# A change to a kernel

A Trainium2 kernel in Tile. Each change is traced through the code before it is run; then its result is given, and at the end why.

## The inputs

From the reference program:

~~~python
kernel_name = 'mk_xattn_ffn_d2_seqx_r4_0f458c'
~~~

The reference program's inputs, by name, type and shape:

~~~text
x: float32 [16, 512, 256]
ctx_1024: float32 [16, 1601, 256]
mask_BxS2_if1: int32 [16, 1601]
L0_xattn_q_w: float32 [256, 256]
L0_xattn_q_b: float32 [256]
L0_xattn_k_w: float32 [256, 256]
L0_xattn_k_b: float32 [256]
L0_xattn_v_w: float32 [256, 256]
L0_xattn_v_b: float32 [256]
L0_xattn_o_w: float32 [256, 256]
L0_xattn_o_b: float32 [256]
L0_ffn_wf: float32 [256, 256]
L0_ffn_uf: float32 [256, 256]
L0_ffn_bf: float32 [256]
L0_ffn_wi: float32 [256, 256]
L0_ffn_ui: float32 [256, 256]
L0_ffn_bi: float32 [256]
L0_ffn_wc: float32 [256, 256]
L0_ffn_uc: float32 [256, 256]
L0_ffn_bc: float32 [256]
L0_ffn_wo: float32 [256, 256]
L0_ffn_uo: float32 [256, 256]
L0_ffn_bo: float32 [256]
L0_ffn_in_c: float32 [256]
L1_xattn_W_q: float32 [256, 256]
L1_xattn_b_q: float32 [256]
L1_xattn_W_k: float32 [256, 256]
L1_xattn_b_k: float32 [256]
L1_xattn_W_v: float32 [256, 256]
L1_xattn_b_v: float32 [256]
L1_xattn_W_o: float32 [256, 256]
L1_xattn_b_o: float32 [256]
L1_ffn_Wg: float32 [8, 256]
L1_ffn_W1: float32 [8, 256, 1024]
L1_ffn_b1: float32 [8, 1024]
L1_ffn_W2: float32 [8, 1024, 256]
L1_ffn_b2: float32 [8, 256]
~~~

## The kernel

This version passes the check below. Parts that the changes do not touch are left out, as marked.

~~~python
import math
from contextlib import ExitStack
from types import SimpleNamespace
import numpy as np
import concourse.bass as bass
import concourse.tile as tile
from concourse import mybir
from concourse._compat import with_exitstack
from concourse.ap import dram_disjoint_views
F32 = mybir.dt.float32
F32R = mybir.dt.float32r
I32 = mybir.dt.int32
AF = mybir.ActivationFunctionType
ALU = mybir.AluOpType
AX = mybir.AxisListType
PSUM = bass.MemoryType.PSUM
DRAM = bass.MemoryType.DRAM
P = 128
D = 256
DS = D + 2
NOWHERE = 1 << 20
H = 16
HD = 16
NG = 4
S = 512
NQ = S // P
SK = 1601
SKP = 1604
NPT = 10
WIN = 64
BW = P + WIN
E = 8
HID = 1024
NEG = -1.0e30
EPS = 1e-5
BQ0, BK0, BV0, BQ1, BK1, BV1, BG, CIN, KROW, QROW, B1 = 0, 4, 8, 10, 12, 14, 16, 22, 24, 25, 26
NCOL = B1 + E * (HID // P)
RO0, RO1, RFO, RB2 = 0, 256, 512, 768
NROW = RB2 + E * D
C_ID, C_UT, C_IOTA = 0, 128, 256
NCST = C_IOTA + E
C_COS, C_SIN, C_BAND, C_CAP = 0, 512, 1024, 1216
NCST0 = C_CAP + BW
def _capacity(tokens):
    return int(round(2 * tokens * 1.05 / E))
@with_exitstack
def tile_kernel(ctx: ExitStack, tc: tile.TileContext, a, out):
    nc = tc.nc
    B = out.shape[0]
    T = B * S
    CAP = _capacity(T)
    NTE = -(-CAP // P)
    CAPP = NTE * P
    const = ctx.enter_context(tc.tile_pool(name="const", bufs=1))
    dram = ctx.enter_context(tc.tile_pool(name="dram", bufs=1, space=DRAM))
    cst = const.tile([P, NCST], F32)
# ... lines 57 to 60 left out
    cols = const.tile([P, NCOL], F32)
    nc.sync.dma_start(out=cols, in_=a["cols"])
    rows = const.tile([1, RB2], F32)
    nc.sync.dma_start(out=rows, in_=a["rows"][:, 0:RB2])
    ones = const.tile([P, P], F32)
    nc.vector.memset(ones, 1.0)
    mhalf = const.tile([P, NQ], F32)
    nc.vector.memset(mhalf, -0.5)
    one_row = ones[0:1, :]
    bg_half = const.tile([P, 4], F32)
    nc.vector.tensor_scalar_mul(bg_half, cols[:, BG : BG + 4], 0.5)
    cu = const.tile([P, NQ, D], F32)
    qscale = const.tile([P, B], F32)
    slots = dram.tile([E * CAPP, DS], F32)
    x1_d = [dram.tile([P, NQ, D], F32, name=f"x1_d{b}") for b in range(B)]
    xnT_d = [dram.tile([P, 2, S], F32, name=f"xnT_d{b}") for b in range(B)]
    x3_d = [dram.tile([P, NQ, D], F32, name=f"x3_d{b}") for b in range(B)]
    def layernorm_stats(pool, x_t, mo, qs):
        for q in qs:
            st = pool.tile([P, 6], F32, name="st")
            nc.vector.bn_stats(st, x_t[:, q, :])
            nc.vector.bn_aggr(mo[:, q, :], st)
    def normalize(pool, o, x_t, mo, engine=nc.gpsimd):
        nc.vector.tensor_scalar_add(mo[:, :, 1], mo[:, :, 1], EPS)
        rs = pool.tile([P, NQ], F32, name="rs")
        nc.gpsimd.tensor_tensor(rs, mo[:, :, 1], mhalf, ALU.pow)
        for q in range(NQ):
            engine.tensor_scalar(
                o[:, q, :], x_t[:, q, :], mo[:, q, 0:1], rs[:, q : q + 1], ALU.subtract, ALU.mult
            )
    def fold_bias(pool, ps, bo, b_v, w_o, b_o):
        bvb = pool.tile([P, 2, P], F32, name="bvb", bufs=1)
# ... lines 93 to 103 left out
    ks_d = [dram.tile([H // 2, P, SKP], F32, name=f"ks_d{i}") for i in range(2)]
    kd_d = [dram.tile([H // 2, P, SKP], F32, name=f"kd_d{i}") for i in range(2)]
    qs_d = [dram.tile([H // 2, P, S], F32, name=f"qs_d{i}") for i in range(2)]
    m_d = dram.tile([B, SKP], F32, name="m_d")
    kept = const.tile([P, 2, -(-SK // P), B // 2], F32)
    rcnt = const.tile([P, B], F32)
    first_weights = [const.tile([P, 2, D], F32, name=f"{n}_w") for n in ("wk1", "wfo", "wq1")]
    wk1, wfo, wq1 = first_weights
    parts = ((0, 402), (402, 402), (804, 400), (1204, 400))
    def stacked(t_d, m, r):
        return t_d[4 * m : 4 * m + 4].rearrange("p (h r d) n -> (p h) r d n", h=2, r=4)[:, r]
    def key_pieces(pool, bank, bufs, pieces=2):
        st = {}
        KN = SKP // pieces
        def split(x, name, n):
            hi = pool.tile([P, n], F32, name=f"{name}hi", bufs=bufs.get(name, 2))
            lo = pool.tile([P, n], F32, name=f"{name}lo", bufs=bufs.get(name, 2))
            nc.vector.tensor_single_scalar(
                hi.bitcast(I32), x.bitcast(I32), -4096, op=ALU.bitwise_and
            )
            nc.gpsimd.tensor_sub(lo, x, hi)
            return hi, lo
        def mask_rows(b):
            st[b, "keep"] = pool.tile([P, SKP], F32, name="keep", bufs=1)
            nc.sync.dma_start(out=st[b, "keep"], in_=m_d[b : b + 1, :].to_broadcast([P, SKP]))
        def load(b, m, i):
            c0, n = parts[i]
            ck = pool.tile([P, 2, bufs.get("ck", S)], F32, name="ck" if "ck" in bufs else "ctxT", bufs=1 if "ck" in bufs else 2)
            nc.sync.dma_start(out=ck[:, :, 0:n], in_=a["ctxT"][b, :, :, c0 : c0 + n])
            st[b, m, i] = ck
        def project(b, m, i):
            c0, n = parts[i]
            ck = st.pop((b, m, i))
            if i == 0:
                st[b, m, "k"] = pool.tile([P, P + SKP], F32, name="kc", bufs=bufs.get("kc", 2))
                nc.gpsimd.memset(st[b, m, "k"][:, 0:P], 0.0)
                st[b, m, "sum"] = pool.tile([P, 4], F32, name="ksum")
# ... lines 141 to 159 left out
        def mean(b, m):
            t = pool.tile([P, 1], F32, name="kmean")
            nc.vector.tensor_reduce(t, st.pop((b, m, "sum")), AX.X, ALU.add, negate=True)
            nc.vector.tensor_mul(t, t, rcnt[:, b : b + 1])
            st[b, m, "mean"] = t
        def part_of(h, o=0):
            return slice(o + h * KN, o + (h + 1) * KN)
        def fill(b, m, h):
            u = pool.tile([P, KN], F32, name="u", bufs=1)
            nc.gpsimd.tensor_scalar(
                u, st[b, "keep"][:, part_of(h)], 1.0, st[b, m, "mean"], ALU.subtract, ALU.mult
            )
            st[b, m, "u"] = u
        def add(b, m, h):
            k = st[b, m, "k"][:, part_of(h, P)]
            nc.vector.scalar_tensor_tensor(
                k, k, cols[:, BK1 + m : BK1 + m + 1], st.pop((b, m, "u")), ALU.add, ALU.add
            )
        def halve(b, m, h):
            st[b, m, h, "halves"] = split(st[b, m, "k"][:, part_of(h, P)], "k", KN)
        def store(b, m, h):
            hi, lo = st.pop((b, m, h, "halves"))
            for r, t in ((0, hi), (2, hi), (1, lo), (3, lo)):
                nc.sync.dma_start(out=stacked(ks_d[b % 2], m, r)[:, :, part_of(h)], in_=t)
        def differ(b, m, h):
            k = st[b, m, "k"]
            u = pool.tile([P, KN], F32, name="u", bufs=1)
            nc.gpsimd.tensor_sub(u, k[:, part_of(h, P)], k[:, part_of(h)])
            st[b, m, "u"] = u
        def halve_d(b, m, h):
            st[b, m, h, "halves"] = split(st.pop((b, m, "u")), "k", KN)
        def store_d(b, m, h):
            hi, lo = st.pop((b, m, h, "halves"))
            for r, t in ((0, hi), (2, hi), (1, lo), (3, lo)):
                nc.sync.dma_start(out=stacked(kd_d[b % 2], m, r)[:, :, part_of(h)], in_=t)
# ... lines 195 to 208 left out
    with ExitStack() as l0:
        wp = l0.enter_context(tc.tile_pool(name="w0", bufs=1))
        pool = l0.enter_context(tc.tile_pool(name="l0", bufs=2))
        psum = l0.enter_context(tc.tile_pool(name="ps0", bufs=1, space=PSUM))
        l0.enter_context(tc.manual_schedule())
        def bank():
            return psum.tile([P, S], F32, name="x", tag="x", bufs=2)
        def weight(name, shape):
            t = wp.tile(shape, F32, name=name)
            nc.sync.dma_start(out=t, in_=a[name])
            return t
        state = {}
        def load_x(b):
            x_t = pool.tile([P, NQ, D], F32, name="x_t")
            nc.sync.dma_start(out=x_t, in_=a["x"][b])
            state[b]["x"] = x_t
        def load(b):
            ctxT = pool.tile([P, 2, S], F32, name="ctxT")
            nc.sync.dma_start(out=ctxT, in_=a["ctxT"][b, :, :, 0:S])
            state[b] = {"ctx": ctxT}
            load_x(b)
# ... lines 230 to 238 left out
        bq_s = wp.tile([P, 4], F32)
        nc.vector.tensor_scalar_mul(bq_s, cols[:, BQ0 : BQ0 + 4], HD**-0.5)
        zero = pool.tile([P, S], F32, name="rot")
        nc.gpsimd.memset(zero, 0.0)
        fill = pool.tile([P, S], F32, name="r")
        nc.vector.tensor_copy(fill, cols[:, QROW : QROW + 1].to_broadcast([P, S]))
        k_d = [dram.tile([NG, P, S], F32, name=f"k_d{i}") for i in range(2)]
        q_d = [dram.tile([NG, P, S], F32, name=f"q_d{i}") for i in range(2)]
        raw_d = [dram.tile([NG, P, S], F32, name=f"raw_d{i}") for i in range(2)]
        rec_d = [dram.tile([H, S], F32, name=f"rec0_d{i}") for i in range(2)]
        nm_d = [dram.tile([HD, P], F32, name=f"nm0_d{i}") for i in range(NG)]
# ... lines 250 to 254 left out
        def load_first_weights():
            for w, name in zip(first_weights, ("wk1", "wfo", "wq1")):
                nc.sync.dma_start(out=w, in_=a[name])
        gates = weight("gates", [P, 6, 2, D])
        uo = weight("uo", [P, 2, D])
        b_out = wp.tile([P, D], F32)
# ... lines 261 to 263 left out
        bo = wp.tile([P, D], F32)
        flat = slots.rearrange("(p r) d -> p (r d)", p=P)
        empty = wp.tile([P, 2, DS], F32)
        nc.gpsimd.memset(empty, 0.0)
        nc.gpsimd.memset(empty[:, :, D + 1 : DS].bitcast(I32), NOWHERE)
        def clear(c):
            nc.sync.dma_start(
                out=flat[:, 2 * c * DS : 2 * (c + 1) * DS],
                in_=empty.rearrange("p r d -> p (r d)"),
            )
        NCH = -(-SK // P)
        n4 = 4 * B
        mask = {}
        def load_masks():
            n = n4
            mask_i = wp.tile([n, SKP // 4], I32)
# ... lines 280 to 282 left out
            by_chunk = wp.tile([nb * NCH, 2, P], I32)
# ... lines 284 to 295 left out
        def count_masks():
            n, mask_i = n4, mask["i"]
            keep = wp.tile([n, SKP // 4], F32)
# ... lines 299 to 301 left out
            count = wp.tile([n, 1], F32)
            nc.vector.tensor_reduce(count, keep, AX.X, ALU.add)
            own = wp.tile([n, B], F32)
# ... lines 305 to 307 left out
            dg = wp.tile([n, B], F32)
            nc.vector.tensor_scalar_mul(dg, own, count)
            mask["dg"] = dg
        def apply_masks():
# ... lines 312 to 318 left out
            none = wp.tile([P, B], F32)
            nc.vector.tensor_scalar(none, qscale, -(HD**0.5), 1.0, ALU.mult, ALU.add)
            kc = wp.tile([nb * NCH, 2, P], F32)
# ... lines 322 to 333 left out
        vts = [[wp.tile([P, 2, H, 32], F32, name=f"v0_{i}{c}") for c in range(2)] for i in range(2)]
# ... lines 335 to 338 left out
        def at(when, fn, *args):
            jobs.append((when, len(jobs), fn, args))
        def stats(b, p):
            if p == 0:
                state[b]["mo"] = pool.tile([P, NQ, 2], F32, name="mo")
            layernorm_stats(pool, state[b]["x"], state[b]["mo"], (2 * p, 2 * p + 1))
        def norm(b, engine=nc.gpsimd):
            x_n = pool.tile([P, NQ, D], F32, name="x_n", bufs=2)
            normalize(pool, x_n, state[b]["x"], state[b].pop("mo"), engine)
            state[b]["x_n"] = x_n
        def add_bias(b):
            x_t = state[b]["x"]
            nc.gpsimd.tensor_add(x_t, x_t, bo[:, None, :].to_broadcast([P, NQ, D]))
        def turn(key, b, k):
            if k == 0:
                state[b][key] = pool.tile([P, 2, S], F32, name=key, bufs=1)
            tp = bank()
            for q in range(NQ):
                nc.tensor.transpose(
                    tp[:, q * P : (q + 1) * P], state[b]["x_n"][:, q, k * P : (k + 1) * P], ident
                )
            nc.scalar.copy(state[b][key][:, k, :], tp)
        def project(b, what, m):
# ... lines 362 to 375 left out
            r = pool.tile([P, S], F32, name="r")
            nc.scalar.activation(r, ps, AF.Identity, bias=bias, scale=mult)
            rot = pool.tile([P, S], F32, name="rot")
# ... lines 379 to 387 left out
        def rope(b, what, m):
            r, rot = state[b].pop(("r", what, m))
            engine = nc.gpsimd if b else nc.vector
            engine.tensor_mul(r, r, cos)
            engine.tensor_mul(rot, rot, sin)
            engine.tensor_add(r, r, rot)
            t_d = (k_d if what == "k" else q_d)[b % 2]
            rows_d = t_d[2 * m : 2 * m + 2].rearrange("g (j s) n -> (g j) s n", s=32)
            for i in range(2):
                nc.sync.dma_start(
                    out=rows_d[:, 8 * i : 8 * i + 8, :], in_=r[64 * i : 64 * i + 64, :]
                )
        def slot(b, g):
            for what, t_d in (("k", k_d), ("q", q_d)):
                t = pool.tile([P, S], F32, name=f"{what}T", bufs=4)
                nc.sync.dma_start(out=t, in_=t_d[b % 2][g])
                state[b][what, g] = t
# ... lines 405 to 421 left out
        def head_tile():
            return psum.tile([P, 2, 256], F32, name="s", tag="s", bufs=5)
        def maxima(b, g, half):
            qT, kT = state[b]["q", g], state[b]["k", g]
            if half == 0:
                state[b]["nm", g] = pool.tile([P, HD], F32, name="nm")
            nm = state[b]["nm", g]
            sc = [head_tile() for j in range(4)]
            for i in range(2):
                q = 2 * half + i
                lo = WIN if q == 0 else 0
                for j in range(4):
                    r0 = 32 * j
# ... lines 435 to 441 left out
            for i in range(2):
                q = 2 * half + i
                lo = WIN if q == 0 else 0
                for j in range(4):
                    tmp = pool.tile([P, BW], F32, name="tmp")
# ... lines 447 to 456 left out
        def shift(b, g):
            ps = bank()
            nc.tensor.matmul(
                ps[0:HD, 0:P], lhsT=state[b].pop(("nm", g)), rhs=ident, start=True, stop=True
            )
            nmT = pool.tile([HD, P], F32, name="nmT")
            nc.scalar.mul(nmT, ps[0:HD, 0:P], -1.0)
            nc.sync.dma_start(out=nm_d[g], in_=nmT)
            nc.sync.dma_start(
                out=state[b]["q", g][HD:P:32, :],
                in_=nm_d[g].rearrange("(j q) p -> j (q p)", j=4),
            )
        def width_of(c):
            return BW if c < NQ - 1 else P
        def scores(b, g, half):
            qT, kT = state[b]["q", g], state[b]["k", g]
# ... lines 473 to 486 left out
            for j in range(4):
                pt = pool.tile([P, 2, BW], F32, name="pt", bufs=10)
                for i, w in ((slice(0, 2), BW),) if half == 0 else ((0, BW), (1, P)):
                    t, c = pt[:, i, 0:w], cap[:, 0:w]
                    if half == 0:
# ... lines 492 to 495 left out
        def values(b, g, half):
            if half == 0:
                state[b]["pv"] = psum.tile([P, S], F32, name="pv", tag="pv", bufs=1)
# ... lines 499 to 512 left out
            if half:
                raw = pool.tile([P, S], F32, name="raw")
                nc.scalar.copy(raw, pv)
                nc.sync.dma_start(out=raw_d[b % 2][g], in_=raw)
        RS = H * S // P
        def recip_a(b):
            den = pool.tile([P, RS], F32, name="den", bufs=1)
            rows_d = raw_d[b % 2].rearrange("g (j s) n -> (g j) s n", s=32)
            nc.sync.dma_start(
                out=den, in_=rows_d[:, HD, :].rearrange("h (r s) -> h r s", s=RS)
            )
            comp = pool.tile([P, 2, S], F32, name="comp", bufs=1)
            for m in range(2):
                nc.sync.dma_start(out=comp[:, m, :], in_=rows_d[8 * m : 8 * m + 8, 0:HD, :])
            state[b]["den"], state[b]["comp"] = den, comp
        def recip_b(b):
# ... lines 529 to 533 left out
            rb = pool.tile([P, 2, S], F32, name="rb", bufs=1)
# ... lines 535 to 539 left out
            state[b]["rb"] = rb
        def divide(b):
            comp, rb = state[b]["comp"], state[b]["rb"]
            for m in range(2):
                nc.gpsimd.tensor_mul(comp[:, m, :], comp[:, m, :], rb[:, m, :])
        def out_proj(b, p):
# ... lines 546 to 557 left out
            po = pool.tile([P, 2 * D], F32, name="po")
# ... lines 559 to 561 left out
        def finish(b):
            nc.sync.dma_start(out=x1_d[b], in_=state[b]["x"])
            norm(b)
        def keep_xT(b):
            nc.sync.dma_start(out=xnT_d[b], in_=state[b]["x1T"])
        def gate(b, n, m):
            o = state[b].setdefault(
                ("o", n), pool.tile([P, 2, S], F32, name=f"gate{n}", bufs=1) if m == 0 else None
# ... lines 570 to 582 left out
            if n < 2:
                bias = bg_half[:, 2 * n + m : 2 * n + m + 1]
            else:
                bias = cols[:, BG + 4 + m : BG + 5 + m]
            nc.scalar.activation(o[:, m, :], ps, AF.Tanh, bias=bias, scale=0.5 if n < 2 else 1.0)
        def step(b, p):
            f, i_, g_ = (state[b]["o", n] for n in range(3))
            c = state["c"]
            if p == 0:
                nc.vector.scalar_tensor_tensor(f, f, 1.0, c, ALU.add, ALU.mult)
                return
            nc.vector.scalar_tensor_tensor(i_, i_, 1.0, g_, ALU.add, ALU.mult)
            nc.gpsimd.tensor_add(f, f, i_)
            c2 = pool.tile([P, 2, S], F32, name="c_t")
            nc.gpsimd.tensor_scalar_mul(c2, f, 0.5)
            state["c"] = c2
            del state[b]
        c_t = pool.tile([P, 2, S], F32, name="c_t")
# ... lines 601 to 606 left out
        for b in range(B):
            s0 = b * T0
            if b:
                at(s0 - 55 if b > 1 else -50, load, b)
            for m in range(2):
                at(s0 - 43 + 2 * m, project, b, "k", m)
                at(s0 - 41 + 3 * m, rope, b, "k", m)
                at(s0 - 39.5 + m, turn, "xT", b, m)
                at(s0 - 35 + 2 * m, project, b, "q", m)
                at(s0 - 33 + 2 * m, rope, b, "q", m)
                at(s0 - 19 + 2 * m, project_v, b, m)
            for p in range(2):
                at(s0 - 51 + 2 * p, stats, b, p)
            at(s0 - 48, norm, b, nc.gpsimd if b else nc.vector)
            for g in range(NG):
                at(s0 - 20 + 8 * g, slot, b, g)
# ... lines 623 to 626 left out
                at(s0 - 8 + 8 * g, shift, b, g)
            s1 = s0 + T0
            last = b == B - 1
            at(s1 + 3, recip_a, b)
            at(s1 + 6, recip_b, b)
            at(s1 + 9.2, load_x, b)
            o = s1 + (10 if last else 13.5)
            at(o, divide, b)
            at(o + 1, add_bias, b)
            for p in range(2):
                at(o + 3.5 + 2 * p, out_proj, b, p)
                at(o + 5.5 + 2 * p, stats, b, p)
            at(o + 8.5, finish, b)
            for k in range(2):
                at(o + 13.5 + k, turn, "x1T", b, k)
            at(o + 16, keep_xT, b)
            o = s1 + (26 if last else 33)
            for n in range(3):
                for m in range(2):
                    at(o + 4 * n + 2 * m, gate, b, n, m)
            for i in range(2):
                at(o + 11 + 2 * i, step, b, i)
# ... lines 649 to 695 left out
    with ExitStack() as l1:
        wp = l1.enter_context(tc.tile_pool(name="w1", bufs=1))
        psum = l1.enter_context(tc.tile_pool(name="ps1", bufs=1, space=PSUM))
        l1.enter_context(tc.manual_schedule())
        def bank():
            return psum.tile([P, S], F32, name="m", tag="m", bufs=3)
        def weight1(name, shape):
            t = wp.tile(shape, F32, name=name)
            nc.sync.dma_start(out=t, in_=a[name])
            return t
# ... lines 706 to 708 left out
        bo = wp.tile([P, D], F32)
        hp = l1.enter_context(tc.tile_pool(name="held", bufs=1))
        pool = l1.enter_context(tc.tile_pool(name="l1", bufs=2))
        VW = HD + 1
        vts = [hp.tile([P, 2, H * VW + 16], F32, name=f"vt{i}") for i in range(7)]
        for t in vts:
            nc.gpsimd.memset(t, 0.0)
        NCH = -(-SK // P)
        PER = NG * NCH
        LEAD = 18
        negmax = hp.tile([P, NQ, P], F32)
        nc.vector.memset(negmax, 0.0)
        shift = hp.tile([P, S], F32)
        tokens = hp.tile([P, B, NQ], I32)
        nc.gpsimd.iota(tokens, pattern=[[S, B], [1, NQ]], base=0, channel_multiplier=NQ)
        seen = hp.tile([P, 2, E], F32)
        nc.vector.memset(seen, 0.0)
        jobs = []
        def at(when, fn, *args):
            jobs.append((when, len(jobs), fn, args))
        def kn_of(c):
            return min(P, SK - c * P)
        state = {b: {} for b in range(B)}
        def load_x(b):
            x_t = pool.tile([P, NQ, D], F32, name="x_t", bufs=1)
            nc.sync.dma_start(out=x_t, in_=x1_d[b])
            xnT = pool.tile([P, 2, S], F32, name="xnT", bufs=1)
            nc.sync.dma_start(out=xnT, in_=xnT_d[b])
            state[b].update(x=x_t, xnT=xnT)
        def hidden(b, p):
# ... lines 739 to 750 left out
            hs = pool.tile([P, 2 * D], F32, name="hs")
# ... lines 752 to 756 left out
        def stats(b, p):
            if p == 0:
                state[b]["mo"] = pool.tile([P, NQ, 2], F32, name="mo")
            layernorm_stats(pool, state[b]["x"], state[b]["mo"], (2 * p, 2 * p + 1))
        def norm(b, x_n):
            normalize(pool, x_n, state[b]["x"], state[b].pop("mo"))
            state[b]["x_n"] = x_n
        def norm2(b):
            x_t = state[b]["x"]
            norm(b, pool.tile([P, NQ, D], F32, name="x_n", bufs=1))
            nc.gpsimd.tensor_add(x_t, x_t, bo[:, None, :].to_broadcast([P, NQ, D]))
        def store_x3(b):
            nc.sync.dma_start(out=x3_d[b], in_=state[b]["x"])
        def turn(key, b, k):
            if k == 0:
                state[b][key] = pool.tile([P, 2, S], F32, name="xT", bufs=1)
            tp = bank()
            for q in range(NQ):
                nc.tensor.transpose(
                    tp[:, q * P : (q + 1) * P], state[b]["x_n"][:, q, k * P : (k + 1) * P], ident
                )
            nc.scalar.copy(state[b][key][:, k, :], tp)
        def project_q(b, m):
# ... lines 780 to 789 left out
            qc = pool.tile([P, S], F32, name="qc", bufs=1)
# ... lines 791 to 794 left out
        def store_q(b, m):
            hi, lo = state[b].pop(("qc", m))
            for r, t in ((0, hi), (1, hi), (2, lo), (3, lo)):
                nc.sync.dma_start(out=stacked(qs_d[b % 2], m, r), in_=t)
        keys = key_pieces(pool, bank, {})
        def load_v(b, p):
            c0 = 2 * p * P
            n = min(2 * P, SKP - c0)
            cv = pool.tile([P, 2, 2 * P], F32, name="cv", bufs=2)
            nc.sync.dma_start(out=cv[:, :, 0:n], in_=a["ctxT"][b, :, :, c0 : c0 + n])
            state[b]["cv", p] = cv
# ... lines 806 to 833 left out
        def load_ks(b, p):
            kst[b, p] = pool.tile([P, SKP], F32R, name="ks", bufs=3)
            nc.sync.dma_start(out=kst[b, p].bitcast(F32), in_=ks_d[b % 2][p])
        def load_qs(b, g):
            qst[b, g] = pool.tile([P, 2, S], F32R, name="qs", bufs=3)
            nc.sync.dma_start(
                out=qst[b, g].bitcast(F32),
                in_=qs_d[b % 2][2 * g : 2 * g + 2].rearrange("h p n -> p h n"),
            )
        def max_pair(b, i):
# ... lines 844 to 846 left out
            if i % 32 == 0:
                pms[b, g] = pool.tile([P, NQ, 4, 4], F32, name="pm")
# ... lines 849 to 864 left out
        def shift_a(b, g):
            nc.vector.tensor_reduce(
                negmax[:, :, 0:P:32], pms.pop((b, g)), AX.X, ALU.max, negate=True
            )
        def shift_b(b, g):
            ps = bank()
            for q in range(NQ):
                nc.tensor.matmul(
                    ps[:, q * P : (q + 1) * P],
                    lhsT=negmax[:, q, :],
                    rhs=ident,
                    start=True,
                    stop=True,
                )
            nc.scalar.copy(shift, ps)
        kds = {}
        runs = ((0, 3), (3, 6), (6, 9), (9, 11), (11, NCH))
        def load_kd(b, g, i):
            c0, c1 = runs[i]
            n = min(c1 * P, SKP) - c0 * P
            t = pool.tile([P, 2, 3 * P], F32R, name="kd", bufs=4)
            nc.sync.dma_start(
                out=t.bitcast(F32)[:, :, 0:n],
                in_=kd_d[b % 2][2 * g : 2 * g + 2, :, c0 * P : c0 * P + n].rearrange(
                    "h p n -> p h n"
                ),
            )
            for c in range(c0, c1):
                kds[b, g, c] = t, (c - c0) * P
        RS = H * S // P
        def gather(b, g, pv):
            raw = pool.tile([P, S], F32, name="raw", bufs=1)
            nc.scalar.copy(raw, pv)
            nc.scalar.dma_start(out=raw_d[b % 2][g], in_=raw)
        def recip_a(b):
            den = pool.tile([P, RS], F32, name="den", bufs=1)
            rows_d = raw_d[b % 2].rearrange("g (j s) n -> (g j) s n", s=32)
            nc.sync.dma_start(out=den, in_=rows_d[:, HD, :].rearrange("h (r s) -> h r s", s=RS))
            comp = pool.tile([P, 2, S], F32, name="comp", bufs=1)
            for m in range(2):
                nc.sync.dma_start(out=comp[:, m, :], in_=rows_d[8 * m : 8 * m + 8, 0:HD, :])
            state[b]["den"], state[b]["comp"] = den, comp
            x_t = pool.tile([P, NQ, D], F32, name="x3_t", bufs=1)
            nc.sync.dma_start(out=x_t, in_=x3_d[b])
            state[b]["x"] = x_t
        def recip_b(b):
            den = state[b].pop("den")
            nc.vector.reciprocal(den, den)
            nc.sync.dma_start(out=rec_d[b % 2].rearrange("h (r s) -> h r s", s=RS), in_=den)
        def recip_c(b):
            rb = pool.tile([P, 2, S], F32, name="rb", bufs=1)
            for m in range(2):
                nc.sync.dma_start(
                    out=rb[:, m, :],
                    in_=rec_d[b % 2][8 * m : 8 * m + 8, None, :].to_broadcast([8, HD, S]),
                )
            state[b]["rb"] = rb
        def divide(b, m):
            comp, rb = state[b]["comp"], state[b]["rb"]
            nc.gpsimd.tensor_mul(comp[:, m, :], comp[:, m, :], rb[:, m, :])
        def out_proj(b, p):
            comp, x_t = state[b]["comp"], state[b]["x"]
            ps = bank()
            for i in range(2):
                q = 2 * p + i
                for m in range(2):
                    nc.tensor.matmul(
                        ps[:, i * D : (i + 1) * D],
                        lhsT=comp[:, m, q * P : (q + 1) * P],
                        rhs=wo1[:, m, :],
                        start=(m == 0),
                        stop=(m == 1),
                    )
            x_p = x_t[:, 2 * p : 2 * p + 2, :].rearrange("p q d -> p (q d)")
            nc.vector.tensor_add(x_p, x_p, ps)
        def norm3(b):
            nc.sync.dma_start(out=out[b], in_=state[b]["x"])
            row = pool.tile([P, NQ, DS], F32, name="row", bufs=2)
            norm(b, row[:, :, 0:D])
            nc.gpsimd.tensor_copy(row[:, :, D + 1 : DS].bitcast(I32), tokens[:, b, :, None])
            state[b]["row"] = row
        def gate(b):
            x3T = state[b]["x3T"]
            ps = bank()
            for q in range(NQ):
                for k in range(2):
                    nc.tensor.matmul(
                        ps[:, q * E : (q + 1) * E],
                        lhsT=x3T[:, k, q * P : (q + 1) * P],
                        rhs=wg[:, k, :],
                        start=(k == 0),
                        stop=(k == 1),
                    )
            lg = pool.tile([P, NQ, E], F32, name="lg", bufs=1)
            nc.vector.tensor_copy(lg.rearrange("p q e -> p (q e)"), ps[:, 0 : NQ * E])
            red = pool.tile([P, NQ], F32, name="red", bufs=1)
            nc.vector.tensor_reduce(red, lg, AX.X, ALU.max)
            nc.vector.tensor_sub(lg, lg, wide(red))
            nc.scalar.activation(lg, lg, AF.Exp)
            state[b]["prob"], state[b]["red"] = lg, red
        def wide(t):
            return t[:, :, None].to_broadcast([P, NQ, E])
        io = iota_e[:, None, :].to_broadcast([P, NQ, E])
        def choose(b, ch):
            prob = state[b]["prob"]
            if ch == 0:
                red = state[b].pop("red")
                nc.vector.tensor_reduce(red, prob, AX.X, ALU.add)
                nc.vector.reciprocal(red, red)
                nc.vector.tensor_mul(prob, prob, wide(red))
                state[b]["top"] = pool.tile([P, 2, NQ], F32, name="top", bufs=2)
                state[b]["first"] = pool.tile([P, 2, NQ], F32, name="first", bufs=1)
                state[b]["hot"] = pool.tile([P, 2, NQ, E], F32, name="hot", bufs=1)
            tmp = pool.tile([P, NQ, E], F32, name="tmp", bufs=1)
            top, first, hot = (state[b][k][:, ch] for k in ("top", "first", "hot"))
            nc.vector.tensor_reduce(top, prob, AX.X, ALU.max)
            nc.vector.tensor_tensor(tmp, prob, wide(top), ALU.is_equal)
            nc.vector.tensor_mul(tmp, tmp, io)
            nc.vector.tensor_reduce(first, tmp, AX.X, ALU.min)
            nc.vector.tensor_tensor(hot, wide(first), io, ALU.is_equal)
            if ch == 0:
                nc.vector.scalar_tensor_tensor(prob, hot, -2.0, prob, ALU.mult, ALU.add)
        def count(b):
            hot = state[b]["hot"]
            ps = bank()
            n = 2 * NQ * E
            before = ps[:, 0:n].rearrange("p (c q e) -> p c q e", c=2, q=NQ)
            hot_f = hot.rearrange("p c q e -> p (c q e)")
            nc.tensor.matmul(ps[:, 0:n], lhsT=upper, rhs=hot_f, start=True, stop=False)
            for q in range(NQ - 1):
                nc.tensor.matmul(
                    before[:, :, q + 1 :, :],
                    lhsT=ones,
                    rhs=hot[:, :, q : q + 1, :].to_broadcast([P, 2, NQ - 1 - q, E]),
                    start=False,
                    stop=False,
                )
            nc.tensor.matmul(ps[:, n : 2 * n], lhsT=ones, rhs=hot_f, start=False, stop=True)
            counts = pool.tile([P, 2 * n], F32, name="counts", bufs=1)
            nc.vector.tensor_copy(counts, ps[:, 0 : 2 * n])
            state[b]["counts"] = counts
        def rank(b):
            ps, hot = state[b].pop("counts"), state[b].pop("hot")
            n = 2 * NQ * E
            before = ps[:, 0:n].rearrange("p (c q e) -> p c q e", c=2, q=NQ)
            now = pool.tile([P, 2, E], F32, name="now", bufs=1)
            nc.vector.tensor_reduce(
                now, ps[:, n : 2 * n].rearrange("p (c q e) -> p c e q", c=2, q=NQ), AX.X, ALU.add
            )
            nc.vector.tensor_add(now, now, seen)
            t4 = pool.tile([P, 2, NQ, E], F32, name="t4", bufs=1)
            pos = pool.tile([P, 2, NQ], F32, name="pos", bufs=1)
            nc.vector.tensor_add(t4, before, seen[:, :, None, :].to_broadcast([P, 2, NQ, E]))
            nc.vector.tensor_mul(t4, t4, hot)
            nc.vector.tensor_reduce(pos, t4, AX.X, ALU.add)
            t3 = pool.tile([P, NQ, E], F32, name="tmp", bufs=1)
            nc.vector.tensor_mul(t3, hot[:, 1], now[:, 0, None, :].to_broadcast([P, NQ, E]))
            nc.vector.tensor_copy(seen, now)
            state[b].update(pos=pos, beside=t3)
        def place(b):
            pos, first = state[b].pop("pos"), state[b].pop("first")
            room = pool.tile([P, 2, NQ], F32, name="room", bufs=1)
            nc.vector.tensor_copy(room[:, 0, :], pos[:, 0, :])
            nc.vector.tensor_reduce(room[:, 1, :], state[b].pop("beside"), AX.X, ALU.add)
            nc.vector.tensor_add(room[:, 1, :], room[:, 1, :], pos[:, 1, :])
            nc.vector.tensor_single_scalar(room, room, float(CAP), op=ALU.is_lt)
            nc.vector.tensor_scalar(
                pos[:, 1, :], pos[:, 1, :], -1.0, float(CAP - 1), ALU.mult, ALU.add
            )
            nc.vector.tensor_scalar(
                first, first, float(CAPP), float(E * CAPP - NOWHERE), ALU.mult, ALU.add
            )
            nc.vector.tensor_add(pos, pos, first)
            nc.vector.tensor_mul(pos, pos, room)
            put = pool.tile([P, 2, NQ], I32, name="put", bufs=2)
            nc.vector.tensor_single_scalar(put, pos, float(NOWHERE), op=ALU.add)
            state[b]["put"] = put
        def weigh(b, ch):
            row, top = state[b]["row"], state[b]["top"]
            nc.gpsimd.tensor_copy(row[:, :, D : D + 1], top[:, ch, :, None])
        views = dram_disjoint_views(slots, 2 * NQ)
        def dispatch(b, ch, q):
            i = ch * NQ + q
            nc.gpsimd.indirect_dma_start(
                out=slots[:, :] if i == 0 else views[i][:, :],
                out_offset=bass.IndirectOffsetOnAxis(ap=state[b]["put"][:, ch, q : q + 1], axis=0),
                in_=state[b]["row"][:, q, :],
                in_offset=None,
                bounds_check=E * CAPP - 1,
                oob_is_err=False,
            )
        probs, banks = {}, {}
        pvs = {}
        def score(b, g, c, jp):
            kn = kn_of(c)
            if c == 0 and jp == 0:
                banks[b, g] = [psum.tile([P, S], F32, name="e", tag="e", bufs=4) for j in range(4)]
                for j, sc in enumerate(banks[b, g]):
                    r0 = 32 * j
                    nc.tensor.matmul(
                        sc,
                        lhsT=ones[r0 : r0 + 32, :],
                        rhs=shift[r0 : r0 + 32, :],
                        start=True,
                        stop=True,
                    )
            kd, o = kds[b, g, c]
            scs = banks[b, g][2 * jp : 2 * jp + 2]
            for jj, sc in enumerate(scs):
                r0 = 64 * jj
                nc.tensor.matmul(
                    sc[0:kn, :],
                    lhsT=kd[r0 : r0 + 64, jp, o : o + kn],
                    rhs=qst[b, g][r0 : r0 + 64, jp, :],
                    start=False,
                    stop=True,
                    skip_group_check=True,
                )
            for jj, sc in enumerate(scs):
                pt = pool.tile([P, S], F32, name="pt", bufs=NPT)
                nc.scalar.activation(pt[0:kn, :], sc[0:kn, :], AF.Exp)
                probs[b, g, c, 2 * jp + jj] = pt
        def value(n, part):
            b, r = divmod(n, PER)
            g, c = divmod(r, NCH)
            kn = kn_of(c)
            first, last = c == 0 and part.start == 0, c == NCH - 1 and part.stop == S
            if first:
                pvs[b, g] = psum.tile([P, S], F32, name="pv", tag="pv", bufs=1)
            pv = pvs[b, g]
            for j in range(4):
                v0 = (4 * g + j) * VW
                nc.tensor.matmul(
                    pv[32 * j : 32 * j + 32, part],
                    lhsT=vts[c // 2][0:kn, c % 2, v0 : v0 + 32],
                    rhs=probs[b, g, c, j][0:kn, part],
                    start=first,
                    stop=last,
                )
            if last:
                gather(b, g, pvs.pop((b, g)))
        for b in range(B):
            s0 = b * PER
            if b:
                at(s0 - 81, keys.mask_rows, b)
            for m, os, o, od in (
                (
                    0,
                    (-75, -73, -71, -68),
                    (-67, -67, -64, -62, -60, -63, -60, -58, -56),
                    (-59, -56, -54, -55, -52, -50),
                ),
                (
                    1,
                    (-51, -45, -38, -36),
                    (-35, -35, -34, -32, -30, -34, -32, -31, -29),
                    (-25, -22, -20, -21, -18, -16),
                ),
            ):
                if b == 0:
                    continue
                for i in range(4):
                    at(s0 + os[i] - 5, keys.load, b, m, i)
                    at(s0 + os[i], keys.project, b, m, i)
                at(s0 + o[0], keys.mean, b, m)
                for h in range(2):
                    at(s0 + o[1 + 4 * h], keys.fill, b, m, h)
                    at(s0 + o[2 + 4 * h], keys.add, b, m, h)
                    at(s0 + o[3 + 4 * h], keys.halve, b, m, h)
                    at(s0 + o[4 + 4 * h], keys.store, b, m, h)
                    at(s0 + od[3 * h], keys.differ, b, m, h)
                    at(s0 + od[1 + 3 * h], keys.halve_d, b, m, h)
                    at(s0 + od[2 + 3 * h], keys.store_d, b, m, h)
            at(s0 - 71, load_x, b)
            for p, o in enumerate((-64, -62)):
                at(s0 + o, hidden, b, p)
            for p, o in enumerate((-57, -55)):
                at(s0 + o, stats, b, p)
            at(s0 - 55, norm2, b)
            at(s0 - 50, store_x3, b)
            for k, o in enumerate((-29, -27)):
                at(s0 + o, turn, "x2T", b, k)
            for m, o in enumerate((-25, -14)):
                at(s0 + o, project_q, b, m)
                at(s0 + o + 1, store_q, b, m)
            for p, o in enumerate((-8, -5, -3, -1, 3, 5, 8)):
                at(s0 + o - 5, load_v, b, p)
                at(s0 + o, project_v, b, p)
            for g in range(NG):
                first = s0 - LEAD + g * NCH
                at(first - 3, load_qs, b, g)
                at(first - 5, load_ks, b, 2 * g)
                at(first, load_ks, b, 2 * g + 1)
                last = first + NCH - 1
                at(last, shift_a, b, g)
                at(last + 1, shift_b, b, g)
                for i, (c, _) in enumerate(runs):
                    at(s0 + g * NCH + c - 6, load_kd, b, g, i)
            s1 = s0 + PER
            d = 2 if b < B - 1 else 0
            at(s1 + 2 + d, recip_a, b)
            at(s1 + 5 + d, recip_b, b)
            at(s1 + 6 + 1.5 * d, recip_c, b)
            for m in range(2):
                at(s1 + 8 + 1.5 * d, divide, b, m)
            for p, o in enumerate((10, 12)):
                at(s1 + o + 1.5 * d, out_proj, b, p)
            for p, o in enumerate((12, 14)):
                at(s1 + o + 1.5 * d, stats, b, p)
            at(s1 + 14 + 1.5 * d, norm3, b)
            for k, o in enumerate((18, 20)):
                at(s1 + o + 1.5 * d, turn, "x3T", b, k)
            at(s1 + 21 + 1.5 * d, gate, b)
            at(s1 + 23 + 1.5 * d, choose, b, 0)
            at(s1 + 25 + 1.5 * d, choose, b, 1)
            at(s1 + 34, count, b)
            at(s1 + 34, rank, b)
            at(s1 + 36, place, b)
            for ch in range(2):
                at(s1 + 36 + 9 * ch, weigh, b, ch)
                for q in range(NQ):
                    at(s1 + 37 + 9 * ch + 2 * q, dispatch, b, ch, q)
        at(-61.5, lambda: fold_bias(pool, bank(), bo, BV1, wo1, RO1))
        jobs.sort(key=lambda x: (x[0], x[1]))
        todo = iter(jobs)
        job = next(todo)
        for n in range(-84, B * PER + 60):
            bm, r = divmod(n + LEAD, PER)
            pairs = []
            if 0 <= bm < B and n + LEAD >= 0:
                g, s = divmod(r, NCH)
                i0 = 32 * g + 2 * s + s // 2
                pairs = list(range(i0, i0 + 2 + s % 2))
            live = 0 <= n < B * PER
            if live:
                b, r = divmod(n, PER)
                g, c = divmod(r, NCH)
                score(b, g, c, 0)
            three = len(pairs) == 3
            halves = [slice(0, S // 2), slice(S // 2, S)] if three else [slice(0, S)]
            if pairs:
                max_pair(bm, pairs[0])
            for i, part in enumerate(halves):
                if 1 <= n <= B * PER:
                    value(n - 1, part)
                if live and i == 0:
                    score(b, g, c, 1)
                if pairs:
                    max_pair(bm, pairs[i + 1])
            while job is not None and job[0] < n + 1:
                job[2](*job[3])
                job = next(todo, None)
        assert job is None
    with ExitStack() as l2:
        pool = l2.enter_context(tc.tile_pool(name="moe", bufs=2))
        psum = l2.enter_context(tc.tile_pool(name="ps2", bufs=2, space=PSUM))
        l2.enter_context(tc.manual_schedule())
        NH = HID // P
        rows_o = out.rearrange("b p q d -> (b p q) d")
        olds = [pool.tile([P, 4, D], F32, name=f"old{i}", bufs=1) for i in range(2)]
        for t in olds:
            nc.vector.memset(t, 0.0)
        blocks = [
            (e, t0, t1)
            for e in range(E)
            for t0, t1 in ((0, 4), (4, 8), (8, 11), (11, 14), (14, NTE))
        ]
        weights, inputs = {}, {}
        def fetch(e):
            w1 = pool.tile([P, 2, HID], F32, name="w1")
            nc.sync.dma_start(out=w1, in_=a["w1"][e])
            w2 = pool.tile([P, NH, D], F32, name="w2")
            nc.sync.dma_start(out=w2, in_=a["w2"][e])
            b2 = pool.tile([P, D], F32, name="b2")
            nc.sync.dma_start(
                out=b2,
                in_=a["rows"][:, RB2 + e * D : RB2 + (e + 1) * D].to_broadcast([P, D]),
            )
            weights[e] = w1, w2, b2
        def load(i):
            e, t0, t1 = blocks[i]
            r0 = e * CAPP + t0 * P
            xe = pool.tile([P, 4, DS], F32, name="xe", bufs=3)
            nc.sync.dma_start(
                out=xe[:, 0 : t1 - t0, :],
                in_=slots[r0 : r0 + (t1 - t0) * P, :].rearrange("(t p) d -> p t d", p=P),
            )
            inputs[i] = xe
        def turn(i):
            e, t0, t1 = blocks[i]
            xeT = pool.tile([P, 2, 512], F32, name="xeT")
            n = (t1 - t0) * P
            for k in range(2):
                tp = psum.tile([P, 512], F32, name="tp", tag="tp")
                for t in range(t1 - t0):
                    nc.tensor.transpose(
                        tp[:, t * P : (t + 1) * P], inputs[i][:, t, k * P : (k + 1) * P], ident
                    )
                nc.vector.tensor_copy(xeT[:, k, 0:n], tp[:, 0:n])
            return xeT
        def token_of(i, t):
            return bass.IndirectOffsetOnAxis(
                ap=inputs[i][:, t, D + 1 : DS].bitcast(I32), axis=0
            )
        def hidden(i, xeT):
            e, t0, t1 = blocks[i]
            n = (t1 - t0) * P
            hT = pool.tile([P, NH, 512], F32, name="hT")
            for m in range(NH):
                ps = psum.tile([P, 512], F32, name="h", tag="h", bufs=3)
                for k in range(2):
                    nc.tensor.matmul(
                        ps[:, 0:n],
                        lhsT=weights[e][0][:, k, m * P : (m + 1) * P],
                        rhs=xeT[:, k, 0:n],
                        start=(k == 0),
                        stop=(k == 1),
                    )
                at = B1 + e * NH + m
                nc.scalar.activation(
                    hT[:, m, 0:n], ps[:, 0:n], AF.Gelu, bias=cols[:, at : at + 1]
                )
            for t in range(t1 - t0):
                nc.gpsimd.indirect_dma_start(
                    out=olds[i % 2][:, t, :],
                    out_offset=None,
                    in_=rows_o,
                    in_offset=token_of(i, t),
                    bounds_check=T - 1,
                    oob_is_err=False,
                )
            return hT
        def output(i, hT):
            e, t0, t1 = blocks[i]
            for t in range(t1 - t0):
                ps = psum.tile([P, 512], F32, name="y", tag="y", bufs=3)
                for m in range(NH):
                    nc.tensor.matmul(
                        ps[:, 0:D],
                        lhsT=hT[:, m, t * P : (t + 1) * P],
                        rhs=weights[e][1][:, m, :],
                        start=(m == 0),
                        stop=(m == NH - 1),
                    )
                y_t = pool.tile([P, D], F32, name="y_t", bufs=4)
                nc.vector.tensor_add(y_t, ps[:, 0:D], weights[e][2])
                nc.vector.scalar_tensor_tensor(
                    y_t, y_t, inputs[i][:, t, D : D + 1], olds[i % 2][:, t, :], ALU.mult, ALU.add
                )
                nc.gpsimd.indirect_dma_start(
                    out=rows_o,
                    out_offset=token_of(i, t),
                    in_=y_t,
                    in_offset=None,
                    bounds_check=T - 1,
                    oob_is_err=False,
                )
        fetch(0)
        for i in range(2):
            load(i)
        xeT = turn(0)
        for i, (e, t0, t1) in enumerate(blocks):
            hT = hidden(i, xeT)
            if t0 == 0 and e + 1 < E:
                fetch(e + 1)
            if i + 2 < len(blocks):
                load(i + 2)
            if i + 1 < len(blocks):
                xeT = turn(i + 1)
            output(i, hT)
def _kparts(w):
    return np.ascontiguousarray(w.reshape(-1, P, w.shape[-1]).transpose(1, 0, 2))
def _columns(v):
    return v.reshape(-1, P).T
def _halves(v):
    return v.reshape(2, 8, 2, 8, *v.shape[1:]).swapaxes(1, 2).reshape(v.shape)
def _both(v):
    return np.concatenate([_columns(_halves(v)), _columns(_halves(v).reshape(4, -1)[[1, 0, 3, 2]])], 1)
def _constants():
    f = np.float32
    c = np.zeros((P, NCST), f)
    i = np.arange(P)
    c[:, C_ID : C_ID + P] = np.eye(P, dtype=f)
    c[:, C_UT : C_UT + P] = (i[:, None] < i[None, :]).astype(f)
    c[:, C_IOTA : C_IOTA + E] = np.arange(E, dtype=f) - 8
    c0 = np.zeros((P, NCST0), f)
    freqs = f(1.0) / f(10000.0) ** (np.arange(8, dtype=f) / f(8))
    ang = np.arange(S, dtype=f)[None, :] * freqs[:, None]
    c0[:, C_COS : C_COS + S] = np.tile(np.cos(ang), (P // 8, 1))
    c0[:, C_SIN : C_SIN + S] = np.tile(np.sin(ang), (P // 8, 1))
    c0[0:64, C_SIN : C_SIN + S] *= -1
    j = np.arange(BW)[None, :]
    seen = (j >= i[:, None]) & (j <= i[:, None] + WIN)
    c0[:, C_BAND : C_BAND + BW] = np.where(seen, f(0), f(NEG))
    c0[:, C_CAP : C_CAP + BW] = np.where(seen, f(-NEG), f(NEG))
    return c, c0
def _layout(i):
    g = {k: np.asarray(v) for k, v in i.items()}
    f = np.float32
    B = g["x"].shape[0]
    ctxT = np.zeros((B, P, 2, SKP), f)
    ctxT[..., :SK] = g["ctx_1024"].reshape(B, SK, 2, P).transpose(0, 3, 2, 1)
    mask = np.zeros((B, SKP), np.int32)
    mask[:, :SK] = g["mask_BxS2_if1"]
    x0, f0, x1 = "L0_xattn_", "L0_ffn_", "L1_xattn_"
    cols = np.concatenate(
        [
            _both(g[x0 + "q_b"]),
            _both(g[x0 + "k_b"]),
            _columns(g[x0 + "v_b"]),
            _columns(g[x1 + "b_q"]),
            _columns(g[x1 + "b_k"]),
            _columns(g[x1 + "b_v"]),
            _columns(g[f0 + "bf"]),
            _columns(g[f0 + "bi"]),
            _columns(g[f0 + "bc"]),
            _columns(g[f0 + "in_c"]),
            _columns(np.tile(np.eye(32, dtype=f)[HD + 1], 4)),
            _columns(np.tile(np.eye(32, dtype=f)[HD], 4)),
# ... lines 1384 to 1417 left out
def kernel(**inputs):
# ... lines 1419 to 1421 left out
    B = arrays["x"].shape[0]
    nc = bacc.Bacc("TRN2", target_bir_lowering=False, num_devices=1)
    aps = {
        k: nc.dram_tensor(f"in_{k}", v.shape, mybir.dt.from_np(v.dtype), kind="ExternalInput").ap()
        for k, v in arrays.items()
    }
    out = nc.dram_tensor("out", (B, P, NQ, D), F32, kind="ExternalOutput").ap()
# ... lines 1429 to 1434 left out
~~~

## The check

Each version is built for the chip and then run in the instruction-level simulator with its race detector on. The run must end, and the outputs must be finite and agree with the reference within bounds. A version can fail by a data race, a semaphore race, a deadlock, NaN or inf, wrong values, a read of memory that it has not written, or a refusal by the build. The simulator fills memory that was never written with NaN and refuses most reads of bytes that still belong to an earlier tile. Tile gives a tile its slot at its first write; tiles of one tag take their slots in the order in which the code first writes them, while other ready work may be reordered; a deadlock over slots is found when the kernel is built.

## Change 1, to the kernel above

~~~diff
--- before.py
+++ after.py
@@ -1117,8 +1117,8 @@
                 (
                     1,
                     (-51, -45, -38, -36),
-                    (-35, -35, -34, -32, -30, -34, -32, -31, -29),
-                    (-25, -22, -20, -21, -18, -16),
+                    (-35, -35, -32, -30, -28, -31, -28, -26, -24),
+                    (-27, -24, -22, -23, -20, -18),
                 ),
             ):
                 if b == 0:
@@ -1152,31 +1152,30 @@
                 at(s0 + o, project_v, b, p)
             for g in range(NG):
                 first = s0 - LEAD + g * NCH
-                at(first - 3, load_qs, b, g)
-                at(first - 5, load_ks, b, 2 * g)
-                at(first, load_ks, b, 2 * g + 1)
+                at(first - (8 if g else 3), load_qs, b, g)
+                at(first - 6, load_ks, b, 2 * g)
+                at(first - 2, load_ks, b, 2 * g + 1)
                 last = first + NCH - 1
                 at(last, shift_a, b, g)
                 at(last + 1, shift_b, b, g)
                 for i, (c, _) in enumerate(runs):
                     at(s0 + g * NCH + c - 6, load_kd, b, g, i)
             s1 = s0 + PER
-            d = 2 if b < B - 1 else 0
-            at(s1 + 2 + d, recip_a, b)
-            at(s1 + 5 + d, recip_b, b)
-            at(s1 + 6 + 1.5 * d, recip_c, b)
+            at(s1 + 2, recip_a, b)
+            at(s1 + 5, recip_b, b)
+            at(s1 + 6, recip_c, b)
             for m in range(2):
-                at(s1 + 8 + 1.5 * d, divide, b, m)
+                at(s1 + 8, divide, b, m)
             for p, o in enumerate((10, 12)):
-                at(s1 + o + 1.5 * d, out_proj, b, p)
+                at(s1 + o, out_proj, b, p)
             for p, o in enumerate((12, 14)):
-                at(s1 + o + 1.5 * d, stats, b, p)
-            at(s1 + 14 + 1.5 * d, norm3, b)
+                at(s1 + o, stats, b, p)
+            at(s1 + 14, norm3, b)
             for k, o in enumerate((18, 20)):
-                at(s1 + o + 1.5 * d, turn, "x3T", b, k)
-            at(s1 + 21 + 1.5 * d, gate, b)
-            at(s1 + 23 + 1.5 * d, choose, b, 0)
-            at(s1 + 25 + 1.5 * d, choose, b, 1)
+                at(s1 + o, turn, "x3T", b, k)
+            at(s1 + 21, gate, b)
+            at(s1 + 23, choose, b, 0)
+            at(s1 + 25, choose, b, 1)
             at(s1 + 34, count, b)
             at(s1 + 34, rank, b)
             at(s1 + 36, place, b)
~~~

### Trace

1. The diff, in order.
   - Hunk 1 retimes the m=1 key jobs (mean, fill, add, halve, store, differ, halve_d, store_d). Tags: `u` (bufs=1), `khi`/`klo` (2), `kmean`, `kc` (2), `keep` (1). DRAM: `ks_d`, `kd_d`.
   - Hunk 2a moves `load_qs` from first-3 to first-8 when g>0 (tag `qs`, bufs=3, reads `qs_d`).
   - Hunk 2b moves `load_ks` 2g from first-5 to first-6, and 2g+1 from first to first-2 (tag `ks`, bufs=3).
   - Hunk 2c drops `d`, so recip_a through choose run 2 to 3 steps earlier for b < B-1. Tags: `den`, `comp`, `x3_t`, `rb`, `mo`, `row`, `xT`, `lg`, `top`, `tmp`.
   - No operand, shape, engine or pool size changes, so no space sum is needed.

2. Job order. Jobs are sorted by (time, insertion), and iteration n runs those with `job[0] < n + 1` after its score, value and pair work. The m=1 order relative to s0 is now: mean -35, fill0 -35, add0 -32, fill1 -31, halve0 -30, then store0 and add1 at -28, differ0 -27, halve1 -26, halve_d0 -24, store1 -24, differ1 -23, store_d0 -22, halve_d1 -20, store_d1 -18. At -28 the h=0 store was inserted before the h=1 add. Each value is m=0's value plus 32, so m=1 now has m=0's internal order.

3. Does a Python key in `st` get overwritten or popped empty? `st[b,m,"u"]` goes fill0 -35, add0 pops -32, fill1 -31, add1 pops -28, differ0 -27, halve_d0 pops -24, differ1 -23, halve_d1 pops -20. It alternates cleanly, and this also serves the single `u` slot. `(b,m,0,"halves")` is set at -30, popped -28, set -24, popped -22. The h=1 key is set -26, popped -24, set -20, popped -18. No pop meets a missing key.

4. Does `differ` read final values? differ0 reads k columns 128..929 and 0..801, written by the memset and add0 (-32). differ1 at -23 reads 930..1731 and 802..1603, which need add0 and add1 (-28). Both adds precede. add1 never touches columns below 930, so differ0 does not need it.

5. `keep` has one slot. `mask_rows(b+1)` runs at s0+52-81 = s0-29. The last printed reader for b is fill1, formerly -34 and now -31, two steps ahead of the reload. The DMA then waits for that release. `kmean` is next taken at s0-15. `kc(b+1,0)` comes at s0-23 and takes the slot of `kc(b,0)`; `kc(b+1,1)` at s0+1 takes that of `kc(b,1)`, last read at -23.

6. `khi`/`klo` have two slots. halve0, halve1, halve_d0, halve_d1 occur at -30, -26, -24, -20. halve_d0 takes halve0's slot, stored at -28, and halve_d1 takes halve1's, stored at -24. The next batch's halve0 is at s0-10, after store_d1 at -18. `project_q` at -25 is partly left out, so its split tag is not visible. If it did share the tag, halve_d0 would want halve1's slot, whose store1 is written just after it. That is Vector waiting on a sync-queue DMA which itself waits only on the earlier halve1, hence no cycle.

7. DRAM ordering. `ks_d` rows for m=1 (p=4..7) are stored by -24, and p=4 is loaded at first-6 with first = s0-18+26 = s0+8, that is s0+2. p=0 is loaded at s0-24 and was stored by s0-56. `kd_d` for m=1 is stored by -18, and its first load, g=2, is at s0+26-6 = s0+20. Each write precedes its read in program order, so the tracked dependency carries the DMA completion wait.

8. `load_qs`. g=0 stays at s0-21, after store_q(0) at -24. g=1 is at s0-5-8 = s0-13 and needs rows 2,3, stored at -24. g=2 is at s0+0 and needs m=1, stored at s0-13. g=3 is at s0+13.
   Slot reuse: group g is last read by score at s0+13g+12 = first+30. The tile three groups later loads at first+39-8 = first+31 (at first+39-3 = first+36 if it is g=0). At iteration first+31, score for the next group runs before jobs and does not touch this tile. The margin is at least one step and holds across batches, since first advances by 13 everywhere and g=0 loads later, at first-3. With the sync queue held on the step first+30 matmuls, could a cycle form? Those matmuls need kd tiles issued earlier on that queue, so it drains.

9. `load_ks`. Loads relative to first: 2g at -6, 2g+1 at -2, 2g+2 at +7, 2g+3 at +11. `max_pair` is partly left out. The old job at `first` ran after that step's pairs, so 2g+1 cannot be read in the first step. If the 32 pairs split 16/16, 2g is last read at step 6 and 2g+1 at step 12. Then the load at -2 takes 2g-2's slot, last read at -7. The load at -6 takes 2g-3's slot, released at -14. The exact split is unseen.

10. Post-attention. The last value of batch b is at n = s1, where `gather` issues the raw store on the Activation queue. recip_a at s1+2 follows it, with `raw_d` giving the dependency; the Trainium skill warns that two DMAs are ordered only by the completion wait, and Tile generates that wait. Then den at +2, reciprocal and rec store at +5, rb at +6, divide at +8, out_proj at +10 and +12. stats p=0 at +12 reads q 0,1 from out_proj p=0. stats p=1 and norm3 tie at +14 with stats inserted first.

11. The `xT` slot, shared by x2T and x3T. x2T(b+1) is last read by project_q m=1 at s1-14. x3T(b) is written at +18,+20 and read by gate at +21. x2T(b+2) is written at s1+52-29 = s1+23. Before the change gate was at +24, after that write was issued; now gate precedes it. This removes an inversion.

12. Remaining tags. `mo` for norm2(b+2) is finished at s1-3, before stats at +12. `row` (2 slots) is written at +14, its last dispatch is at +52, and the next row at +66 has the other slot. `top` and `hot` are written at +23,+25 and read by +45. `tmp` is taken at +23, +25 and +34, read at +36, and next at +75. x3_d was stored at s0-50, long before recip_a. count, rank, weigh and dispatch keep their times, so `seen` and the disjoint views are unaffected.

13. Weighing. No key, slot, DRAM or ordering fault is reached. The riskiest new access is the early `load_qs` into a slot read until first+30, closed by the job `at(first - (8 if g else 3), load_qs, b, g)` landing at first+31. The residual doubt is the unseen `max_pair` order and `project_q` tag. The forecast is a pass.

Verdict before the run: it passes the check (chance of passing: 88 in 100).

### Result

The version passed the check. It also gave the right result on a Trainium2 chip.

## Why change 1 passed

A near version produced NaN or inf:

~~~text
NonfiniteError: qs_d0_127 has 131072 nan elements, 100%
~~~

From that version to this one:

~~~diff
--- before.py
+++ after.py
@@ -1118,6 +1118,6 @@
                     1,
                     (-51, -45, -38, -36),
-                    (-35, -35, -34, -32, -30, -34, -32, -31, -29),
-                    (-25, -22, -20, -21, -18, -16),
+                    (-35, -35, -32, -30, -28, -31, -28, -26, -24),
+                    (-27, -24, -22, -23, -20, -18),
                 ),
             ):
@@ -1153,5 +1153,5 @@
             for g in range(NG):
                 first = s0 - LEAD + g * NCH
-                at(first - 8, load_qs, b, g)
+                at(first - (8 if g else 3), load_qs, b, g)
                 at(first - 6, load_ks, b, 2 * g)
                 at(first - 2, load_ks, b, 2 * g + 1)
~~~

The easiest break is the first group's `load_qs`. With `LEAD = 18`, group 0 has `first` = s0-18. The producer is `at(s0 + o, project_q, b, m)`, followed by `store_q` one step later: m=0 at s0-25 and s0-24, m=1 at s0-14 and s0-13.

`first - 8` would put group 0's load at s0-26, two steps before its store. The conditional keeps it at s0-21. Groups 1, 2 and 3 load at s0-13, s0 and s0+13, after the stores at s0-24, s0-13 and s0-13, so the lead of 8 is safe for them.

The near version used 8 for every group. Batch 0 then reads `qs_d[0]` before any write, so the simulator's fill gives NaN. The message fits: `qs_d0_127` with 131072 NaN elements is 2 x 128 x 512, exactly the two stacks one `load_qs` reads. The rule: a dependency follows program order, so a read written before its store does not wait for that store. From batch 2 on, the same inversion would take an earlier batch's rows (not run).

The trace in hindsight. The forecast was right. Step 8 decided it: it puts group 0 at s0-21 after the store at s0-24, and groups 1 to 3 after theirs. One detail of step 1 is false: it lists mean among the retimed jobs, but the old and new tuples both begin with -35, -35, so mean and the fill of h=0 keep their times; nothing later rests on it. Recounting gives the same slot margin, first+30 against first+31. The printed loop gives 32 pairs to a group, with pairs 15 and 16 both in step 6, but which `ks` tile each pair reads is decided in the left-out lines of `max_pair`, so the 16/16 split stays an assumption. Step 13 names that slot reuse as the riskiest access, while the near run shows the store-before-load order of group 0 to be the tighter point; step 8 had already closed it. Steps 6 and 9 rested on left-out `project_q` and `max_pair`, and step 6's "no cycle" was a guess. The pass shows that neither breaks this version.

To carry over. When a prefetch from a DRAM scratch tensor is moved earlier by a per-group offset, compute each group's load time in the first batch against the job that stores those rows; here, for `qs_d`, the first group has the least lead over its producer.
